# A change to a kernel

A Trainium2 kernel in raw Bass. Each change is traced through the code before it is run; then its result is given, and at the end why.

## The inputs

From the reference program:

~~~python
kernel_name = 'mk_vit_tower_postln_d2_tok_img768_r4_66b065'
~~~

The reference program's inputs, by name, type and shape:

~~~text
x: float32 [32, 3, 84, 84]
L0_tok_conv_w: float32 [192, 3, 16, 16]
L0_tok_conv_b: float32 [192]
L0_tok_pos_table: float32 [1024, 192]
L0_attn_Wq: float32 [192, 48]
L0_attn_Wkv: float32 [192, 384]
L0_attn_Wproj: float32 [192, 192]
L0_attn_bproj: float32 [192]
L0_ffn_Wg: float32 [192, 8]
L0_ffn_W1: float32 [8, 192, 768]
L0_ffn_b1: float32 [8, 768]
L0_ffn_W2: float32 [8, 768, 192]
L0_ffn_b2: float32 [8, 192]
L1_attn_Wq: float32 [192, 384]
L1_attn_Wk: float32 [192, 384]
L1_attn_Wv: float32 [192, 192]
L1_attn_lambda_p: float32 [12, 1, 1]
L1_attn_Wo: float32 [192, 192]
L1_attn_bo: float32 [192]
L1_ffn_Wg: float32 [8, 192]
L1_ffn_bg: float32 [8]
L1_ffn_Wqkv: float32 [576, 192]
L1_ffn_bqkv: float32 [576]
L1_ffn_Wproj: float32 [192, 192]
L1_ffn_bproj: float32 [192]
L1_ffn_A: float32 [8, 16, 192]
L1_ffn_ba: float32 [8, 16]
L1_ffn_Bm: float32 [8, 576, 16]
L1_ffn_bb: float32 [8, 576]
~~~

## The kernel

This version passes the check below. Parts that the changes do not touch are left out, as marked.

~~~python
from contextlib import ExitStack
import concourse.bass as bass
from concourse import mybir
F32 = mybir.dt.float32
F32R = mybir.dt.float32r
BF16 = mybir.dt.bfloat16
I32 = mybir.dt.int32
ALU = mybir.AluOpType
ACT = mybir.ActivationFunctionType
AX = mybir.AxisListType
B, CIN, IMG, PATCH = 32, 3, 84, 16
SIDE = 32
NB = IMG // PATCH
N = NB * NB
T = B * N
C = 192
CA, CB = 128, C - 128
KP = CIN * PATCH * PATCH
KCH = KP // 128
TT = (T + 127) // 128
TP = TT * 128
PAIRS = (TT + 1) // 2
IG = 4
G = B // IG
GT = IG * N
HALF = T // 2
EPS = 1e-5
E, HID = 8, 768
HC = HID // 128
TOPK = 2
PICKS = TOPK * TT
NBLK = (TOPK * T - E) // 128 + E
NDYN = NBLK - E
THR = (T - 1) // 128
WBUF, XBUF, YBUF = 7, 4, 3
# ... lines 36 to 39 left out
HALF_HC = HC // 2
# ... lines 41 to 44 left out
WC = 256
# ... lines 46 to 54 left out
MOEC = [("tri", 128), ("every", 128), ("iota128", 128), ("ids", 3 * PICKS), ("thr", THR), ("before", (E + 1) * E), ("over", E),
# ... lines 56 to 62 left out
def rows(t):
    return min(128, T - 128 * t)
def view(ap, dims):
    return bass.AP(tensor=ap.tensor, offset=ap.offset, ap=[list(ap.ap[0])] + [list(d) for d in dims])
def build(nc, io):
    with ExitStack() as ctx:
        def sb(name, shape, dt=F32, scope=ctx):
            return scope.enter_context(nc.sbuf_tensor(name, shape, dt))
        def sem(name):
            return ctx.enter_context(nc.semaphore(name))
        ps = ctx.enter_context(nc.psum_tensor("ps", [128, 8, 512], F32))
# ... lines 74 to 76 left out
        def col(pack, cols, name, r0=0, r1=None):
            at = 0
# ... lines 79 to 88 left out
        tri, every, iota128, ids = (col(moec_h, MOEC[:4], n) for n in ("tri", "every", "iota128", "ids"))
        thresholds, before, over_base = (col(moec, MOEC, n) for n in ("thr", "before", "over"))
        iota_blk, spare_row = (col(moec, MOEC, n) for n in ("iota_blk", "spare_row"))
# ... lines 92 to 121 left out
        gates = sb("gates", [128, G, E])
        pick_at = sb("pick_at", [128, 2, PICKS])
        s0 = view(h_tok[:, 0, 0:1], [[16 * D0, 2], [D0, 16], [1, D0]])
        e0 = view(x_tok[:, 0, 0:1], [[16 * D0, 2], [D0, 16], [1, D0]])
# ... lines 126 to 131 left out
        o0 = sb("o0", [128, 2 * T], scope=early)
        a0T = sb("a0T", [128, 16, 128], scope=early)
        pat_hi = sb("pat_hi", [128, 2, WC + T], F32R, scope=early)
        pat_lo = sb("pat_lo", [128, 2, CA + T], F32R, scope=early)
# ... lines 136 to 139 left out
        ob = sb("ob", [CB + 1, T], scope=late)
# ... lines 141 to 155 left out
        ffn = ExitStack()
        w1t = sb("w1t", [128, 4, WCOLS], scope=ffn)
        with ExitStack() as first:
            pat = sb("pat", [128, KCH, C + T], scope=first)
# ... lines 160 to 168 left out
        w1t_top = sb("w1t_top", [128, 1, WCOLS], scope=ffn)
        over_cmp = sb("over_cmp", [128, E * THR], scope=ffn)
        over_count = sb("over_count", [128, E], scope=ffn)
        over_part = sb("over_part", [128, E + 1, E], scope=ffn)
        over_at = sb("over_at", [128, E + 1], scope=ffn)
        over_to = sb("over_to", [128, E], scope=ffn)
        places = sb("places", [128, 2, TT, E], scope=ffn)
        picked = sb("picked", [128, TOPK, TT, E], scope=ffn)
        pick_mask = sb("pick_mask", [128, TT, E], BF16, scope=ffn)
# ... lines 178 to 187 stand in the diff
        unused = sb("unused", [128, NBLK], scope=ffn)
        from_row = sb("from_row", [128, NBLK], I32, scope=ffn)
        to_row = sb("to_row", [128, NBLK], I32, scope=ffn)
        xs = sb("xs", [128, XBUF, C], scope=ffn)
        xga = sb("xga", [CA, 2, 128], scope=ffn)
        xgb = sb("xgb", [128, 2, 128], scope=ffn)
        hid = sb("hid", [128, 2, HID], scope=ffn)
        ys = sb("ys", [128, YBUF, C], scope=ffn)
        y2 = sb("y2", [128, TT, TOPK, C], scope=ffn)
        ffn.close()
        k_bd = sb("k_bd", [128, 3, HQ, T])
        x_hi = sb("x_hi", [CA, T], F32R)
        x_lo = sb("x_lo", [CA, T], F32R)
        xt_hi = sb("xt_hi", [128, T], F32R)
        xt_lo = sb("xt_lo", [128, T], F32R)
# ... lines 203 to 205 left out
        oa = sb("oa", [CA, T])
# ... lines 207 to 213 left out
        gathered = [sem(f"gathered{b}") for b in range(XBUF)]
# ... lines 215 to 241 left out
        centre_ready, shift_back_ready = sem("centre_ready"), sem("shift_back_ready")
        veps_ready, rstd_ready = sem("veps_ready"), sem("rstd_ready")
        x_ready = sem("x_ready")
        dve_chain = sem("dve_chain")
        x_cast, x_split, x_twice = sem("x_cast"), sem("x_split"), sem("x_twice")
        logits_ready, logits_read = sem("logits_ready"), sem("logits_read")
        shift_ready, gexp_ready, gates_ready = sem("shift_ready"), sem("gexp_ready"), sem("gates_ready")
        gT_ready = sem("gT_ready")
# ... lines 250 to 255 stand in the diff
        z_ready, hid_done = sem("z_ready"), sem("hid_done")
        y_ready, ys_done = sem("y_ready"), sem("ys_done")
        y2_half = sem("y2_half")
        wqk_cast, wqk_split = sem("wqk_cast"), sem("wqk_split")
        lam_ready = sem("lam_ready")
        ch_act, ch_dve = sem("ch_act"), sem("ch_dve")
        v_ready, v_flat, v_placed = sem("v_ready"), sem("v_flat"), sem("v_placed")
        e_scaled = sem("e_scaled")
        qk_ready, qk_act, qk_dve = sem("qk_ready"), sem("qk_act"), sem("qk_dve")
        s1_ready, s1_shifted, s1_exp = sem("s1_ready"), sem("s1_shifted"), sem("s1_exp")
        p1_ready, p1T_ready, p1T_done = sem("p1_ready"), sem("p1T_ready"), sem("p1T_done")
        o1_ready, o1_done = sem("o1_ready"), sem("o1_done")
        hw_ready, hwT_ready, hw_done = sem("hw_ready"), sem("hwT_ready"), sem("hw_done")
        def wait(eng, s, value):
            if not isinstance(value, int) or value > 0:
# ... lines 271 to 276 stand in the diff
            return view(sum_out(t), [[RUN, 3], [1, CB]])
        def in_runs(x):
            return x.rearrange("p (r c) -> p r c", r=3)
        def spread(dst, src, j):
            whole = 512 // N
            cut = 512 - whole * N
            if j == 0:
                return [(view(dst[:, 0:1], [[32, whole], [1, N]]), view(src[:, 0:1], [[N, whole], [1, N]])),
                        (dst[:, 32 * whole:32 * whole + cut], src[:, whole * N:512])]
            rest = N - cut
            return [(dst[:, 32 * whole + cut:32 * whole + N], src[:, 0:rest]),
                    (view(dst[:, 32 * (whole + 1):32 * (whole + 1) + 1], [[32, B - whole - 1], [1, N]]),
                     view(src[:, rest:rest + 1], [[N, B - whole - 1], [1, N]]))]
        def dense(x):
            return x.rearrange("p (b n) -> p b n", n=N)
        def unpadded(x):
            return view(x[:, 0:1], [[32, B], [1, N]])
        QK_ORDER = [("k", 0), ("q", 0), ("k", 1), ("q", 1), ("k", 2), ("q", 2)]
        QK_BANKS = [[0, 1, 4, 6, 0, 1], [6, 7, 6, 7, 6, 7]]
        FF_ORDER = [("k", 0), ("kq", 1), ("q", 0)]
# ... lines 297 to 300 left out
        def images(x, n):
            return view(x[:, 32 * HALF_IMG * n:32 * HALF_IMG * n + 1], [[32, HALF_IMG], [1, N]])
# ... lines 303 to 314 left out
        def queries_out(quad, n):
            par, a = quad // 2, quad % 2
            rr = slice(32 * quad, 32 * quad + 32)
            return (q0[rr, par, a, 8 * n:8 * n + 8, :],
                    view(ps[rr, 6 + n, N * par:N * par + 1], [[2 * N, 8], [1, N]]))
        def slotted(x, n):
            return view(x[:, 16 * B * n:16 * B * n + 1], [[32, B // 2], [1, N]])
        def dense_half(x, n):
            return view(x[:, HALF * n:HALF * n + 1], [[N, B // 2], [1, N]])
# ... lines 324 to 330 left out
        def reorder(h, half):
            pairs = []
            for rr in range(4):
                n0 = (rr - 2 * h * N) % 4
                count = len(range(n0, 2 * N, 4))
                src = ps[32 * h:32 * h + D0, O0_BANK[half], n0:n0 + 1]
                at = 2 * HALF * half + (2 * h * N + n0) // 4
# ... lines 338 to 348 left out
        def _(sp):
# ... lines 350 to 379 left out
            sp.wait_ge(expert_ready, 1)
# ... lines 381 to 383 left out
            for b in range(YBUF):
                sp.wait_ge(scattered[b], 16 * len(range(b, NBLK, YBUF)))
# ... lines 386 to 396 left out
        def _(pool):
            count = {}
            def fill(ap, value, s):
                pool.memset(ap, value).then_inc(s, 1)
                count[s] = count.get(s, 0) + 1
                pool.wait_ge(s, count[s])
# ... lines 403 to 428 left out
            for r in range(3):
                pool.wait_ge(inv_ready, r + 1)
                wait(pool, a0T_ready, r - 1)
                for gg in range(2):
                    out, part, inv = weighted0(r, gg)
                    ins = pool.tensor_tensor(out, part, inv, ALU.mult)
                ins.then_inc(a0_ready, 1)
                pool.wait_ge(a0_ready, r + 1)
            def rsqrt(layer, pairs=range(PAIRS)):
                for pair in pairs:
                    ts = slice(2 * pair, min(2 * pair + 2, TT))
# ... lines 440 to 442 left out
                    if layer == 0:
                        pool.tensor_tensor(shift_back[:, ts], neg_mean[:, ts], rstd[:, ts], ALU.mult).then_inc(shift_back_ready, 1)
# ... lines 445 to 455 left out
            def gather(j):
                b = j % XBUF
                if j >= XBUF:
                    pool.wait_ge(xs_turned, j - XBUF + 1)
                pool.indirect_dma_start(xs[:, b, :], None, io["x_rows"], bass.IndirectOffsetOnAxis(from_row[:, j:j + 1], 0)).then_inc(gathered[b], 16)
            def scatter(j):
                b = j % YBUF
                pool.wait_ge(ys_done, j + 1)
                pool.indirect_dma_start(io["y_rows"], bass.IndirectOffsetOnAxis(to_row[:, j:j + 1], 0), ys[:, b, :], None).then_inc(scattered[b], 16)
            pool.wait_ge(rows_out, 16 * PAIRS)
            pool.wait_ge(from_ready, 1)
            for j in range(XBUF + 2):
# ... lines 468 to 473 stand in the diff
                if 1 <= j < 9:
                    fill(v_bd[:, B // 8 * (j - 1):B // 8 * j, :, :], 0.0, vbd_zero)
                if j == 9:
                    split_wqk_heads()
                if j == 10:
                    split_wqk_ends()
                if j == 11:
                    fill(p1[:, :, :, :, N:32], 0.0, vbd_zero)
# ... lines 482 to 490 left out
            pool.wait_ge(y_ready, NBLK)
# ... lines 492 to 503 left out
            def place_values(call, n, first, last):
# ... lines 505 to 508 left out
                for k in range(first, last):
                    i, h = k // HQ, k % HQ
                    src = view(v_f[32 * i:32 * i + 32, 4 * n, 16 * h:16 * h + 1], [[C, 4], [64, 3], [1, 16]])
                    dst = view(v_bd[32 * h:32 * h + 32, 4 * n * IG + i, 0, 16 * h:16 * h + 1], [[IG * C, 4], [64, 3], [1, 16]])
                    pool.tensor_copy(dst, src).then_inc(v_placed, 1)
                    pool.wait_ge(v_placed, 32 * call + 16 * n + k + 1)
            def add_sets(g):
# ... lines 516 to 518 left out
                blk = e1[:, g % 2, :, :].rearrange("p (a b c) m -> p a b c m", a=2, b=3)
                pool.tensor_tensor(p1[:, g % 2, 0:2, :, 0:N], blk[:, :, 0], blk[:, :, 1], ALU.add)
                pool.tensor_tensor(p1[:, g % 2, 2, :, 0:N], blk[:, 0, 2], blk[:, 1, 2], ALU.add).then_inc(p1_ready, 1)
# ... lines 522 to 547 left out
        def _(pe):
# ... lines 549 to 551 left out
            def to_channels(layer, first, tiles):
                for t in tiles:
                    n = rows(t)
                    at = 128 * (t % 4)
# ... lines 556 to 562 left out
                    pe.transpose(ps[0:CB, first + 2 + t // 4, at:at + n], x_tok[0:n, t, CA:C], ident[0:n, 0:n]).then_inc(xT_ready, 1)
# ... lines 564 to 568 left out
            for k in range(KCH):
# ... lines 570 to 580 left out
                for n in range(2):
# ... lines 582 to 584 left out
                    mm = pe.matmul(ps[:, 2 + n, 0:HALF], hi[:, CA:WC], lo[:, tok], start=False, stop=final)
                    if final:
                        mm.then_inc(conv_done, 1)
                    elif n:
                        mm.then_inc(chunk_done, 1)
# ... lines 590 to 612 left out
            def keys_by_values(g):
                pe.wait_ge(kv_act, g + 1)
                pe.wait_ge(kv_dve, g + 1)
                for a in range(2):
                    at = IG * D0 * (2 * (g % 2) + a)
                    for h in range(HG0):
                        mm = pe.matmul(ps[32 * h:32 * h + 32, g // 2, at:at + IG * D0], k0[:, g, HG0 * a + h, :],
                                       v0[:, g % 4, HG0 * a + h, :, :], start=True, stop=True)
                mm.then_inc(s0_ready, 1)
            def turn_a0(r):
# ... lines 623 to 629 left out
                for j in range(4):
                    mm = pe.transpose(ps[:, 4 + r % 2, 128 * j:128 * j + 128],
                                      a0[:, r % 2, j // 2, 2 * (j % 2):2 * (j % 2) + 2, :, :], ident)
                mm.then_inc(a0T_ready, 1)
            def by_queries(r):
# ... lines 635 to 640 left out
                for j in range(4):
                    mm = pe.matmul(ps[:, O0_BANK[r // 2] + r % 2, 4 * N * j:4 * N * j + 4 * N], a0T[:, 4 * r + j, :],
                                   q0[:, :, :, 4 * r + j, :].rearrange("p a b t -> p (a b) t"), start=True, stop=True)
                if r % 2:
                    mm.then_inc(o0_ready, 1)
# ... lines 646 to 650 left out
            def project0(t):
                n = rows(t)
                for s in range(2):
                    mm = pe.matmul(sum_out(t), view(o0[:, 256 * t + s:256 * t + s + 1], [[2, n]]), wp0[:, s, :],
                                   start=False, stop=(s == 1), skip_group_check=True)
                mm.then_inc(proj_ready, 1)
# ... lines 657 to 659 left out
            def gate_projection():
                pe.wait_ge(centred, 2)
                for s in range(2):
                    part, out = slice(128 * s, 128 * s + 128), ps[:, 7, 488 + E * s:488 + E * s + E]
                    pe.matmul(out, wp0ta[:, part], res_a[:, LOGIT_AT:RES_A], start=True, stop=False)
                    mm = pe.matmul(out, wp0tb[:, part], res_b[:, 0:E], start=False, stop=True)
                mm.then_inc(wp_gated, 1)
# ... lines 667 to 695 left out
            for t in range(TT):
                half = 1 if 128 * t + rows(t) <= HALF else 2
# ... lines 698 to 704 left out
            for t in range(TT - 1):
                pe.matmul(ps[:, RANK_BANK, E * (t + 1):E * (TT + 1)].rearrange("p (t e) -> p t e", e=E), every, view(pick_mask[:, t, :], [[0, TT - t], [1, E]]),
                          start=(t == 0), stop=False, skip_group_check=True)
            pe.matmul(ps[:, RANK_BANK, 0:E * (TT - 1)], tri, pick_mask[:, 0:TT - 1, :], start=False, stop=False, skip_group_check=True)
            n = rows(TT - 1)
            pe.matmul(ps[:, RANK_BANK, E * (TT - 1):E * TT], tri[0:n, :], pick_mask[0:n, TT - 1, :], start=False, stop=False, skip_group_check=True)
            pe.matmul(ps[:, RANK_BANK, E * TT:E * (TT + 1)], every[0:n, :], pick_mask[0:n, TT - 1, :], start=False, stop=True, skip_group_check=True).then_inc(ranks_ready, 1)
            keep_busy(1, 6, 384)
            for i in range(PICKS):
# ... lines 714 to 720 stand in the diff
                pe.wait_ge(gathered[j % XBUF], 16 * (j // XBUF + 1))
                wait(pe, xg_done, 3 * (j - 1))
                bank = XT_BANK[j % 2]
                pe.transpose(ps[:, bank, 0:128], xs[:, j % XBUF, 0:CA], ident)
                pe.transpose(ps[0:CB, bank, 128:256], xs[:, j % XBUF, CA:C], ident).then_inc(xs_turned, 1)
            def block_free(j):
                pe.wait_ge(w_in[j % WBUF], 16 * (j // WBUF + 1))
                wait(pe, hid_done, j - 1)
            def block_heads(j, opens):
                w = weights(j)
                pe.wait_ge(xg_done, 3 * j + 1)
                for k in range(HC):
                    mm = pe.matmul(hidden_out(j, k), w[:, 128 * k:128 * k + 128], xga[:, j % 2, :],
                                   start=(opens and k % HALF_HC == 0), stop=not opens, skip_group_check=True)
                return mm
            def block_tails(j, opens):
                w = weights(j)
                pe.wait_ge(xg_done, 3 * (j + 1))
                for k in range(HALF_HC):
                    tail = slice(TAIL_AT + 128 * k, TAIL_AT + 128 * k + 128)
                    pe.matmul(hidden_out(j, k), w[0:CB, tail], xgb[0:CB, j % 2, :], start=(opens and k == 0), stop=not opens, skip_group_check=True)
                    mm = pe.matmul(hidden_out(j, HALF_HC + k), w[CB:128, tail], xgb[CB:128, j % 2, :], start=(opens and k == 0), stop=not opens, skip_group_check=True)
                return mm
            def block_out(j):
# ... lines 745 to 756 stand in the diff
                block_heads(j, True)
                if j == 0:
                    turn_rows(1)
                block_tails(j, False).then_inc(z_ready, 1)
                block_free(j + 1)
                block_tails(j + 1, True)
                block_heads(j + 1, False).then_inc(z_ready, 1)
                if j + 2 < NBLK:
                    turn_rows(j + 2)
# ... lines 766 to 771 stand in the diff
                    out = ps[:, V_BANKS[call][n][(g % 4) // 2], 256 * (g % 2):256 * (g % 2) + C]
                    x, w = terms[k]
                    mm = pe.matmul(out, padded(x, g), w, start=(k == 0 and g % 2 == 0), stop=(k == len(terms) - 1), skip_group_check=True)
                return mm
            def scores(call, g, slots):
                if g >= 2:
                    pe.wait_ge(s1_shifted, G * call + g - 1)
                for bank, slot, row, stack in slots:
                    for i in range(IG):
                        tok = GT * g + N * i
                        keys = k_bd[row:row + 64, stack, :, tok:tok + N]
                        at = tok - HALF * (g // 4)
                        mm = pe.matmul(ps[32 * i:32 * i + 32, 2 * (g % 2) + bank, 4 * N * slot:4 * N * slot + 4 * N],
                                       qT[row:row + 64, stack, g // 4, at:at + 32], keys, start=True, stop=True)
                mm.then_inc(s1_ready, 1)
            def turn(call, g):
# ... lines 788 to 791 left out
                for b in range(3):
                    mm = pe.transpose(ps[:, 4, 128 * b:128 * b + 128], p1[:, g % 2, b, :, :], ident[:, :])
                mm.then_inc(p1T_ready, 1)
            def times_v(call, g):
# ... lines 796 to 801 left out
                for b in range(3):
                    for i in range(IG):
                        rr = 64 * (b % 2)
                        at = (128 if b == 2 else 0) + N * i
                        mm = pe.matmul(ps[rr:rr + 64, 5, at:at + N], v_bd[:, IG * g + i, b, :],
                                       p1T[:, g % 2, b, 32 * i:32 * i + N], start=True, stop=True)
                mm.then_inc(o1_ready, 1)
            def project(call, t, wa, wb):
# ... lines 810 to 812 left out
                cols = slice(128 * t, 128 * t + rows(t))
                out = ps[0:rows(t), PROJ_BANKS[t // 2], (t % 2) * C:(t % 2) * C + C]
                pe.matmul(out, oa[:, cols], wa, start=True, stop=False)
                pe.matmul(out, ob[:, cols], wb, start=False, stop=True).then_inc(proj_ready, 1)
            def late_steps(call, slots, wa, wb):
                for step in range(4, G + 3):
                    if step < G + 2:
                        keep_busy(2 * (step % 2), 1, 384)
                    if step < G:
                        if step == 4:
                            pe.wait_ge(qk_act, [10, 14][call])
                        scores(call, step, slots)
# ... lines 825 to 841 left out
            def split_job(n, job):
                kind, stack = QK_ORDER[job]
                at = (2 * C if kind == "k" else 0) + 128 * stack
# ... lines 845 to 890 left out
            def adapters(gs):
                for g in gs:
                    pe.matmul(adapter_out(g), padded(xpa, g), wag2a, start=(g % 3 == 0), stop=False, skip_group_check=True)
                    mm = pe.matmul(adapter_out(g), padded(xpb[0:CB + 1], g), wag2b, start=False, stop=True, skip_group_check=True)
# ... lines 895 to 907 left out
            def turn_gates(n):
                for g in range(4 * n, 4 * n + 4):
                    mm = pe.transpose(ps[0:E, 6, 128 * (g % 4):128 * (g % 4) + 128], gates[:, g, :], ident)
                mm.then_inc(gT_ready, 1)
            def turn_adapted(n):
                for g in range(4 * n, 4 * n + 4):
                    mm = pe.transpose(ps[:, 7, 128 * (g % 4):128 * (g % 4) + 128], hw_tok[:, g, :], ident)
                mm.then_inc(hwT_ready, 1)
            pe.wait_ge(gates_ready, 2)
# ... lines 917 to 930 left out
            for k in range(3):
                mm = values(1, 0, second_v, k)
            mm.then_inc(v_ready, 1)
# ... lines 934 to 954 left out
            for k in range(3):
                mm = values(1, 1, second_v, k)
            mm.then_inc(v_ready, 1)
            late_steps(1, slots2, wp2a, wp2b)
        @block.scalar
        def _(act):
# ... lines 961 to 1094 left out
            def queries_done(stack, n, src):
                copy(qT[:, stack, n, 0:HALF], src).then_inc(qk_act, 1)
# ... lines 1097 to 1125 left out
            def split_out(n, job):
                kind, stack = QK_ORDER[job]
# ... lines 1128 to 1163 left out
            def product_out(n, job):
                kind, stack = FF_ORDER[job]
# ... lines 1166 to 1190 left out
        def _(dve):
            links = [0]
            def link(ins):
                links[0] += 1
                ins.then_inc(dve_chain, 1)
                dve.wait_ge(dve_chain, links[0])
            def over(ap, n):
                return bass.AP(tensor=ap.tensor, offset=ap.offset, ap=[list(d) for d in ap.ap] + [[0, n]])
            dve.memset(warm[:, :], 0.0).then_inc(warm_set, 1)
            dve.memset(minus_mean[:, :], -1.0 / C).then_inc(warm_set, 1)
            for k in range(KCH):
# ... lines 1202 to 1211 left out
                if k == 3:
                    dve.wait_ge(pos_in, 16)
                    for s, m in ((0, CA), (1, CB)):
                        dve.tensor_scalar(pos[0:m, s, :], pos_t[0:m, s, 0:N], pos_t[0:m, s, N:N + 1], None, ALU.add).then_inc(pos_ready, 1)
# ... lines 1216 to 1219 left out
            def x0_out(n):
# ... lines 1221 to 1224 left out
                dve.tensor_tensor(dense0(xpa[:, tok]), dense0(ps[:, n, 0:HALF]), again(CA, 0), ALU.add).then_inc(x0_done, 1)
# ... lines 1226 to 1228 left out
                dve.tensor_tensor(dense0(xpb[0:CB, tok]), dense0(xpb[0:CB, tok]), again(CB, 1), ALU.add).then_inc(tail_summed, 1)
                dve.wait_ge(tail_summed, n + 1)
                dve.tensor_tensor(xpb[0:CB, tok], xpb[0:CB, tok], ps[0:CB, 2 + n, 0:HALF], ALU.add).then_inc(x0_done, 1)
# ... lines 1232 to 1242 left out
            def shift0(r):
# ... lines 1244 to 1247 left out
                dve.tensor_tensor(s0[:, r % 2], round_of(r), over(st0[:, 0, :], D0), ALU.subtract).then_inc(s0_shifted, 1)
# ... lines 1249 to 1269 left out
            dve.tensor_tensor(res_a[:, LOGIT_AT:RES_A], ps[:, 7, 480:480 + E], wg0a, ALU.add).then_inc(centred, 1)
            dve.tensor_tensor(res_b[0:CB, 0:E], ps[0:CB, 7, 480:480 + E], wg0b[0:CB], ALU.add).then_inc(centred, 1)
# ... lines 1272 to 1302 left out
            def stats_of(layer, pair, first, res):
                t0, t1 = 2 * pair, min(2 * pair + 2, TT)
                n = rows(t0)
                if layer == 1:
                    dve.wait_ge(y2_in[pair], 16 * TOPK)
# ... lines 1308 to 1316 left out
                else:
                    dve.wait_ge(proj_ready, (layer - (layer > 1)) * TT + t1)
                    dve.tensor_tensor(h_tok[0:n, t0:t1, :], ps[0:n, first, 0:(t1 - t0) * C].rearrange("p (t c) -> p t c", c=C),
                                      res[0:n, t0:t1, :], ALU.add).then_inc(summed, 1)
# ... lines 1321 to 1330 left out
                dve.tensor_scalar(veps[:, t0:t1], mv[:, t0:t1, 1], EPS, None, ALU.add).then_inc(veps_ready, 1)
            def normalized(layer, pair):
                dve.wait_ge(rstd_ready, PAIRS * layer + pair + 1)
                for t in range(2 * pair, min(2 * pair + 2, TT)):
                    n = rows(t)
                    dve.tensor_scalar(x_tok[0:n, t, :], h_tok[0:n, t, :], mv[0:n, t, 0:1], rstd[0:n, t:t + 1],
                                      ALU.subtract, ALU.mult).then_inc(x_ready, 1)
# ... lines 1338 to 1343 left out
            def two_picks():
                raw = view(ps[:, 2, LOGIT_AT:LOGIT_AT + 1], [[256, TT], [1, E]])
                W = lambda k: gate_w[:, k, 0:TT, :]
                S = lambda k: gate_s[:, k, 0:TT]
                grid = view(iota8[:, 0:1], [[0, TT], [1, E]])
                dve.wait_ge(proj_ready, TT)
                link(dve.tensor_reduce(S(0), raw, AX.X, ALU.max))
                dve.tensor_tensor(W(0), raw, over(S(0), E), ALU.subtract).then_inc(logits_read, 1)
                dve.wait_ge(logits_read, 1)
                link(dve.scalar_tensor_tensor(W(7), W(0), 0.0, grid, ALU.is_ge, ALU.mult))
                link(dve.tensor_reduce(S(2), W(7), AX.X, ALU.min))
                link(dve.tensor_tensor(W(3), grid, over(S(2), E), ALU.is_equal))
                link(dve.scalar_tensor_tensor(W(5), W(3), -3.0e38, W(0), ALU.mult, ALU.add))
                link(dve.tensor_reduce(S(1), W(5), AX.X, ALU.max))
                link(dve.tensor_tensor(W(6), W(5), over(S(1), E), ALU.is_equal))
                link(dve.tensor_tensor(W(7), W(6), grid, ALU.mult))
                link(dve.tensor_reduce(S(3), W(7), AX.X, ALU.min))
                link(dve.tensor_tensor(W(4), grid, over(S(3), E), ALU.is_equal))
                dve.tensor_tensor(pick_mask[:, :, :], W(3), W(4), ALU.add).then_inc(picks_ready, 1)
            def pick_gates():
                W = lambda k: gate_w[:, k, 0:TT, :]
                S = lambda k: gate_s[:, k, 0:TT]
                dve.wait_ge(gexp_ready, 1)
                link(dve.tensor_reduce(S(4), W(2), AX.X, ALU.add))
                link(dve.reciprocal(S(5), S(4)))
                link(dve.tensor_tensor(W(7), W(2), over(S(5), E), ALU.mult))
                link(dve.tensor_tensor(W(6), W(3), W(4), ALU.add))
                dve.tensor_tensor(gates[:, 0:TT, :], W(7), W(6), ALU.mult).then_inc(gates_ready, 1)
# ... lines 1372 to 1375 left out
            def gating(n, factor):
                tiles = G
                W = lambda k: gate_w[:, k, 0:tiles, :]
                S = lambda k: gate_s[:, k, 0:tiles]
                grid = view(iota8[:, 0:1], [[0, tiles], [1, E]])
                dve.wait_ge(logits_ready, 1)
                for g0, k in ((0, 3), (3, 3), (6, 2)):
                    ins = dve.tensor_copy(gate_w[:, 0, g0:g0 + k, :], view(adapter_out(g0)[:, 128:129], [[128 + E, k], [1, E]]))
                ins.then_inc(logits_read, 1)
                dve.wait_ge(logits_read, 2)
                link(dve.tensor_reduce(S(0), W(0), AX.X, ALU.max))
                dve.tensor_tensor(W(1), W(0), over(S(0), E), ALU.subtract).then_inc(shift_ready, 1)
                for pick in range(2):
                    src, top, hot = W(0) if pick == 0 else W(5), S(pick), W(3 + pick)
                    if pick:
                        link(dve.scalar_tensor_tensor(W(5), W(3), -3.0e38, W(0), ALU.mult, ALU.add))
                        link(dve.tensor_reduce(S(1), W(5), AX.X, ALU.max))
                    link(dve.tensor_tensor(W(6), src, over(top, E), ALU.is_equal))
                    link(dve.tensor_tensor(W(7), W(6), grid, ALU.mult))
                    link(dve.tensor_reduce(S(2 + pick), W(7), AX.X, ALU.min))
                    link(dve.tensor_tensor(hot, grid, over(S(2 + pick), E), ALU.is_equal))
                link(dve.tensor_tensor(W(6), W(3), W(4), ALU.add))
                dve.wait_ge(gexp_ready, n + 1)
                link(dve.tensor_reduce(S(4), W(2), AX.X, ALU.add))
                link(dve.reciprocal(S(5), S(4)))
                link(dve.tensor_tensor(W(7), W(2), over(S(5), E), ALU.mult))
                dve.scalar_tensor_tensor(gates[:, 0:tiles, :], W(7), factor, W(6), ALU.mult, ALU.mult).then_inc(gates_ready, 1)
            dve.wait_ge(ranks_ready, 1)
# ... lines 1404 to 1444 stand in the diff
                bank = XT_BANK[j % 2]
                dve.tensor_copy(xga[:, j % 2, :], ps[:, bank, 0:128]).then_inc(xg_done, 1)
                for r0 in (0, CB):
# ... lines 1448 to 1457 stand in the diff
                dve.tensor_tensor(ys[:, j % YBUF, :], ps[:, Y_BANK[j % 2], 0:C], weights(j)[:, B2_AT:B2_AT + C], ALU.add).then_inc(ys_done, 1)
            for half in (range(2), range(2, PAIRS)):
                for pair in half:
                    stats_of(1, pair, None, x_tok)
                for pair in half:
                    normalized(1, pair)
            def keys_out(bank, stack, n):
                src = ps[:, bank, 0:HALF]
                dve.tensor_tensor(k_bd[:, stack, :, n * HALF:n * HALF + HALF], view(src, [[0, HQ], [1, HALF]]),
                                  over(head_mask1[:, :], HALF), ALU.mult).then_inc(qk_dve, 1)
# ... lines 1468 to 1480 left out
            for bank, slot, h in ((0, 1, 0), (1, 1, 4), (1, 2, 8)):
                link(dve.tensor_scalar(lam[:, bank, slot, :], lam_exp[:, h:h + HQ], -1.0, None, ALU.mult))
            def attention(call, two_sets):
                def shift(g):
# ... lines 1485 to 1487 left out
                    if two_sets:
                        parts = [(0, 24, view(ps[:, first, 0:1], [[512, 2], [N, 12], [1, N]]))]
                    else:
                        parts = [(0, 8, view(ps[:, first, 0:1], [[N, 8], [1, N]])), (8, 12, view(ps[:, first + 1, 0:1], [[N, 4], [1, N]]))]
                    for a, b, src in parts:
# ... lines 1493 to 1499 left out
                        link(dve.tensor_reduce(top2, src, AX.X, ALU.max))
                        ins = dve.tensor_tensor(s, src, over(top2, N), ALU.subtract)
                    ins.then_inc(s1_shifted, 1)
                def norm(g):
# ... lines 1504 to 1508 left out
                    link(dve.tensor_reduce(total, e, AX.X, ALU.add))
                    link(dve.reciprocal(inv, total))
                    p = p1[:, g % 2]
                    if two_sets:
                        link(dve.tensor_tensor(coef, inv, lam[:, :, :, :].rearrange("p a b c -> p (a b c)"), ALU.mult))
                        dve.tensor_tensor(e, e, over(coef, N), ALU.mult).then_inc(e_scaled, 1)
                    else:
# ... lines 1516 to 1519 left out
                        dve.tensor_tensor(p[:, 1, :, 0:N], e[:, 8:12], over(inv[:, 8:12], N), ALU.mult).then_inc(p1_ready, 1)
# ... lines 1521 to 1532 left out
            def adapt(n):
                dve.wait_ge(gates_ready, 2)
# ... lines 1535 to 1549 left out
def kernel(**inputs):
# ... lines 1551 to 1555 left out
    x = a["x"][:, :, :crop, :crop].reshape(B, CIN, NB, PATCH, NB, PATCH)
    tok = np.arange(T)
    row = np.arange(128)
    at = np.arange(NB) * SIDE // NB
    pos = a["L0_tok_pos_table"].reshape(SIDE, SIDE, C)[at][:, at].reshape(N, C)
    def stacked(w):
        w = w.reshape(C, 2, C)
        return np.concatenate([w[:, 0, :128], w[:, 1, :128], w[:, 0, 128:], w[:, 1, 128:]], axis=1)
    def cut(w):
        return np.concatenate([w[..., :CA], w[..., C:C + CA], w[..., C + CA:2 * C], w[..., CA:C], w[..., 2 * C:]], axis=-1)
    def pack(rows, cols, parts):
        out = np.zeros((rows, sum(w for _, w in cols)), np.float32)
# ... lines 1568 to 1573 left out
    wq0 = np.zeros((C, 2, 2, 32), np.float32)
    wq0[:, :, :, :D0] = a["L0_attn_Wq"].reshape(C, 1, 2, D0)
    wp0 = np.zeros((4, 32, 2, C), np.float32)
    wp0[:, :D0] = a["L0_attn_Wproj"].reshape(2, 4, D0, C).transpose(1, 2, 0, 3)
    wp0[0, D0, 0] = a["L0_attn_bproj"]
    wp0 = wp0.reshape(128, 2, C)
    wp0_runs = np.zeros((128, 2, 3, RUN), np.float32)
    wp0_runs[..., :CB] = wp0.reshape(128, 2, 3, CB)
    wp0_t = wp0.transpose(2, 1, 0).reshape(C, 256)
    res_a = np.zeros((128, 2, RUN), np.float32)
    res_a[:, :, :CB] = np.eye(128).reshape(128, 2, CB)
    res_b = np.zeros((CB, RUN), np.float32)
    res_b[:, E:] = np.eye(CB)
    full = {
        "wkv0": a["L0_attn_Wkv"], "wq0": wq0.reshape(C, 128), "wg0": a["L0_ffn_Wg"],
        "wq1": stacked(a["L1_attn_Wq"]), "wk1": stacked(a["L1_attn_Wk"]), "wv1": a["L1_attn_Wv"],
        "wo1": a["L1_attn_Wo"], "wg2": a["L1_ffn_Wg"].T, "wa2": a["L1_ffn_A"].reshape(E * R, C).T,
        "wqkv": cut(a["L1_ffn_Wqkv"].T), "wp2": a["L1_ffn_Wproj"].T,
    }
    bias = {"wo1": a["L1_attn_bo"], "wg2": a["L1_ffn_bg"], "wa2": a["L1_ffn_ba"].reshape(-1),
# ... lines 1594 to 1596 left out
    top["wp0"] = [(0, wp0_runs.reshape(128, 2, 3 * RUN)[:, :, :LW].reshape(128, 2 * LW))]
    top["lam"] = [(0, np.broadcast_to(a["L1_attn_lambda_p"].reshape(1, H1), (128, H1)))]
    top["wbm"] = [(0, cut(a["L1_ffn_Bm"].transpose(0, 2, 1).reshape(E * R, 3 * C)))]
    low["wqkv"].append((96, cut(a["L1_ffn_bb"])))
    consts = {
        "ident": [(0, np.eye(128))],
        "mask1": [(0, row[:, None] % 64 // D1 == np.arange(HQ)[None, :])],
        "iota8": [(0, np.tile(np.arange(E) - E, (128, 1)))],
        "wp0ta": [(0, wp0_t[:CA])], "wp0tb": [(0, wp0_t[CA:])],
        "resa": [(0, res_a.reshape(128, RES_A))], "resb": [(0, res_b)],
    }
    everywhere = lambda v: [(0, np.broadcast_to(np.asarray(v, np.float32).reshape(1, -1), (128, np.size(v))))]
    e_of, blk = np.arange(E), np.arange(NBLK)
    first_id = np.concatenate([T * k + 128 * np.arange(TT) for k in range(TOPK)])
    moec = {
        "tri": [(0, row[:, None] < row[None, :])], "every": [(0, np.ones((128, 128)))],
# ... lines 1613 to 1621 stand in the diff
    b1 = a["L0_ffn_b1"].reshape(E, HC, 128).transpose(0, 2, 1)
    wt = np.concatenate([w1[:, :CA], tails, w2.reshape(E, HC, 128, C).transpose(0, 2, 1, 3).reshape(E, 128, HC * C), b1,
                         np.zeros((E, 128, B2_AT - B1_AT - HC), np.float32), np.broadcast_to(a["L0_ffn_b2"][:, None, :], (E, 128, C))], axis=2)
    pos_t = np.zeros((2, 128, N + 1), np.float32)
    for s, part in ((0, slice(0, CA)), (1, slice(CA, C))):
        m = part.stop - part.start
        pos_t[s, :m, :N], pos_t[s, :m, N] = pos.T[part], a["L0_tok_conv_b"][part]
    arrays = {
        "pat": np.concatenate([a["L0_tok_conv_w"].reshape(C, KP).T, x.transpose(1, 3, 5, 0, 2, 4).reshape(KP, T)], axis=1),
        "pos_t": pos_t.transpose(1, 0, 2).reshape(128, 2 * (N + 1)),
# ... lines 1632 to 1638 left out
    for name, v in arrays.items():
        feed[f"in_{name}"] = np.ascontiguousarray(v)
        io[name] = nc.dram_tensor(f"in_{name}", v.shape, F32, kind="ExternalInput").ap()
    io["x_rows"] = nc.dram_tensor("x_rows", (T, C), F32).ap()
    io["y_rows"] = nc.dram_tensor("y_rows", (TOPK * T + 128 * NBLK, C), F32).ap()
    io["out"] = nc.dram_tensor("out", (T, C), F32, kind="ExternalOutput").ap()
    build(nc, io)
    r = run(nc, [feed], core_ids=[0])
    return r.results[0]["out"].reshape(B, N, C)
~~~

## The check

Each version is built for the chip and then run in the instruction-level simulator with its race detector on. The run must end, and the outputs must be finite and agree with the reference within bounds. A version can fail by a data race, a semaphore race, a deadlock, NaN or inf, wrong values, a read of memory that it has not written, or a refusal by the build. The simulator fills memory that was never written with NaN and refuses most reads of bytes that still belong to an earlier tile.

## Change 1, to the kernel above

~~~diff
--- before.py
+++ after.py
@@ -178,10 +178,10 @@
         slots = sb("slots", [128, 2, PICKS], I32, scope=ffn)
         slot_row = sb("slot_row", [128, PICKS], BF16, scope=ffn)
         in_row = sb("in_row", [128, PICKS, 128], BF16, scope=ffn)
-        in_blk = sb("in_blk", [128, PICKS, NBLK], BF16, scope=ffn)
-        blk_ids = sb("blk_ids", [128, PICKS, NBLK, 3], BF16, scope=ffn)
+        in_blk = sb("in_blk", [128, PICKS * NBLK], BF16, scope=ffn)
+        blk_ids = sb("blk_ids", [128, PICKS * NBLK * 3], BF16, scope=ffn)
+        home = sb("home", [128, PICKS], scope=ffn)
         found = sb("found", [128, NBLK, 3], scope=ffn)
-        from_at = sb("from_at", [128, NBLK], scope=ffn)
         blk_cmp = sb("blk_cmp", [128, NDYN, E], scope=ffn)
         blk_sum = sb("blk_sum", [128, NDYN], scope=ffn)
         blk_expert = sb("blk_expert", [128, NDYN], I32, scope=ffn)
@@ -250,6 +250,7 @@
         gT_dve = sem("gT_dve")
         picks_ready, ranks_ready = sem("picks_ready"), sem("ranks_ready")
         onehot_ready, ids_ready = sem("onehot_ready"), sem("ids_ready")
+        ranks_read, moved_ready = sem("ranks_read"), sem("moved_ready")
         from_ready, to_ready, expert_ready = sem("from_ready"), sem("to_ready"), sem("expert_ready")
         moec_cast = sem("moec_cast")
         xs_turned, xg_done = sem("xs_turned"), sem("xg_done")
@@ -271,6 +272,15 @@
                 eng.wait_ge(s, value)
         TURN = {2: 0, 3: 1}
         RANK_BANK, IDS_BANK = 6, 7
+        HOME, MOVED = slice(0, E), slice(E, NBLK)
+        def ids_out(blks):
+            return ps[:, IDS_BANK, 0:3 * E] if blks == HOME else ps[:, 4, 256:256 + 3 * NDYN]
+        def one_hot_of(blks):
+            n = blks.stop - blks.start
+            return in_blk[:, PICKS * blks.start:PICKS * blks.stop].rearrange("p (i b) -> p i b", b=n)
+        def ids_of(blks):
+            n = blks.stop - blks.start
+            return blk_ids[:, 3 * PICKS * blks.start:3 * PICKS * blks.stop].rearrange("p (i b v) -> p i b v", b=n, v=3)
         def sum_out(t):
             return ps[0:rows(t), 2 + t // 2, 256 * (t % 2):256 * (t % 2) + LW]
         def sum_of(t):
@@ -468,6 +478,9 @@
                 gather(j)
             pool.wait_ge(to_ready, 1)
             for j in range(NBLK):
+                if j + XBUF + 2 == E:
+                    pool.wait_ge(from_ready, 2)
+                    pool.wait_ge(to_ready, 2)
                 if j + XBUF + 2 < NBLK:
                     gather(j + XBUF + 2)
                 scatter(j)
@@ -714,7 +727,7 @@
                 if i % TT == 0:
                     pe.wait_ge(onehot_ready, i // TT + 1)
                 n = rows(i % TT)
-                mm = pe.matmul(ps[:, IDS_BANK, 0:3 * NBLK], in_row[0:n, i, :], blk_ids[0:n, i, :, :].rearrange("p b v -> p (b v)"), start=(i == 0), stop=(i == PICKS - 1))
+                mm = pe.matmul(ids_out(HOME), in_row[0:n, i, :], ids_of(HOME)[0:n, i, :, :].rearrange("p b v -> p (b v)"), start=(i == 0), stop=(i == PICKS - 1))
             mm.then_inc(ids_ready, 1)
             keep_busy(1, 4, 384)
             def turn_rows(j):
@@ -745,12 +758,19 @@
                 w = weights(j)
                 pe.wait_ge(hid_done, j + 1)
                 if j == 0:
-                    pe.wait_ge(from_ready, 1)
+                    pe.wait_ge(ranks_read, 1)
+                    pe.wait_ge(to_ready, 1)
                 wait(pe, ys_done, j - 1)
                 for k in range(HC):
                     mm = pe.matmul(ps[:, Y_BANK[j % 2], 0:C], hid[:, j % 2, 128 * k:128 * k + 128], w[:, OUT_AT + C * k:OUT_AT + C * k + C],
                                    start=(k == 0), stop=(k == HC - 1))
                 mm.then_inc(y_ready, 1)
+            def moved_ids():
+                pe.wait_ge(moved_ready, 1)
+                for i in range(PICKS):
+                    n = rows(i % TT)
+                    mm = pe.matmul(ids_out(MOVED), in_row[0:n, i, :], ids_of(MOVED)[0:n, i, :, :].rearrange("p b v -> p (b v)"), start=(i == 0), stop=(i == PICKS - 1))
+                mm.then_inc(ids_ready, 1)
             turn_rows(0)
             for j in range(0, NBLK, 2):
                 block_free(j)
@@ -766,6 +786,8 @@
                     turn_rows(j + 3)
                 block_out(j)
                 block_out(j + 1)
+                if j == 0:
+                    moved_ids()
             keep_busy(2, 10, 384)
             def values(call, n, terms, k):
                 for g in range(4 * n, 4 * n + 4):
@@ -1404,41 +1426,57 @@
             rank = ps[:, RANK_BANK, 0:TT * E].rearrange("p (t e) -> p t e", e=E)
             totals = ps[:, RANK_BANK, TT * E:(TT + 1) * E]
             hot = gate_w[:, 3:5, 0:TT, :]
-            link(dve.tensor_tensor(over_cmp[:, :].rearrange("p (e m) -> p e m", m=THR), over(totals, THR), view(thresholds, [[0, E], [1, THR]]), ALU.is_gt))
-            link(dve.tensor_reduce(over_count[:, :], over_cmp[:, :].rearrange("p (e m) -> p e m", m=THR), AX.X, ALU.add))
-            link(dve.tensor_tensor(over_part[:, :, :], view(over_count[:, :], [[0, E + 1], [1, E]]), before.rearrange("p (i n) -> p i n", i=E + 1), ALU.mult))
-            link(dve.tensor_reduce(over_at[:, :], over_part[:, :, :], AX.X, ALU.add))
-            link(dve.scalar_tensor_tensor(over_to[:, :], over_at[:, 0:E], 128.0, over_base, ALU.mult, ALU.add))
-            link(dve.scalar_tensor_tensor(places[:, 0], rank, 128.0, view(over_to[:, :], [[0, TT], [1, E]]), ALU.is_ge, ALU.mult))
-            link(dve.tensor_tensor(places[:, 1], rank, places[:, 0], ALU.add))
-            link(dve.tensor_tensor(picked[:, :, :, :], hot, view(places[:, 1, 0, 0:1], [[0, TOPK], [1, TT * E]]).rearrange("p k (t e) -> p k t e", e=E), ALU.mult))
-            link(dve.tensor_reduce(pick_at[:, 0, :].rearrange("p (k t) -> p k t", k=TOPK), picked[:, :, :, :], AX.X, ALU.add))
             first_e = gate_s[:, 2:4, 0:TT]
-            link(dve.scalar_tensor_tensor(slots[:, 0, :].rearrange("p (k t) -> p k t", k=TOPK), first_e, 128.0,
-                                          pick_at[:, 0, :].rearrange("p (k t) -> p k t", k=TOPK), ALU.mult, ALU.add))
-            link(dve.tensor_scalar(slots[:, 1, :], slots[:, 0, :], 7, None, ALU.arith_shift_right))
+            as_picks = lambda x: x.rearrange("p (k t) -> p k t", k=TOPK)
+            def slots_of(ranks):
+                link(dve.tensor_tensor(picked[:, :, :, :], hot, view(ranks, [[0, TOPK], [1, TT * E]]).rearrange("p k (t e) -> p k t e", e=E), ALU.mult))
+                link(dve.tensor_reduce(as_picks(pick_at[:, 0, :]), picked[:, :, :, :], AX.X, ALU.add))
+                link(dve.scalar_tensor_tensor(as_picks(slots[:, 0, :]), first_e, 128.0, as_picks(pick_at[:, 0, :]), ALU.mult, ALU.add))
+                link(dve.tensor_scalar(slots[:, 1, :], slots[:, 0, :], 7, None, ALU.arith_shift_right))
+            def ids_in(blks, at):
+                n = blks.stop - blks.start
+                link(dve.tensor_tensor(one_hot_of(blks), over(at, n), view(iota_blk[:, blks], [[0, PICKS], [1, n]]), ALU.is_equal))
+                return dve.tensor_tensor(ids_of(blks), over(one_hot_of(blks), 3), view(ids, [[3, PICKS], [0, n], [1, 3]]), ALU.mult)
+            def rows_found(blks, count):
+                n = blks.stop - blks.start
+                dve.wait_ge(ids_ready, count)
+                got = ids_out(blks).rearrange("p (b v) -> p b v", v=3)
+                link(dve.tensor_copy(found[:, blks, :], got))
+                dve.tensor_tensor(from_row[:, blks], found[:, blks, 0], found[:, blks, 1], ALU.add).then_inc(from_ready, 1)
+                link(dve.scalar_tensor_tensor(unused[:, blks], found[:, blks, 2], 0.0, spare_row[:, blks], ALU.is_equal, ALU.mult))
+                link(dve.tensor_tensor(unused[:, blks], unused[:, blks], found[:, blks, 0], ALU.add))
+                dve.scalar_tensor_tensor(to_row[:, blks], unused[:, blks], -2048.0, found[:, blks, 2], ALU.add, ALU.add).then_inc(to_ready, 1)
+            slots_of(ps[:, RANK_BANK, 0:1])
+            link(dve.scalar_tensor_tensor(as_picks(home[:, :]), as_picks(pick_at[:, 0, :]), 128.0, first_e, ALU.is_lt, ALU.mult))
             link(dve.scalar_tensor_tensor(slot_row[:, :], slots[:, 1, :], -128.0, slots[:, 0, :], ALU.mult, ALU.add))
-            link(dve.tensor_tensor(in_blk[:, :, :], over(slots[:, 1, :], NBLK), view(iota_blk, [[0, PICKS], [1, NBLK]]), ALU.is_equal))
-            dve.tensor_tensor(blk_ids[:, :, :, :], over(in_blk[:, :, :], 3), view(ids, [[3, PICKS], [0, NBLK], [1, 3]]), ALU.mult)
+            ids_in(HOME, home[:, :])
             for k in range(TOPK):
                 part = slice(TT * k, TT * k + TT)
                 dve.tensor_tensor(in_row[:, part, :], over(slot_row[:, part], 128), view(iota128, [[0, TT], [1, 128]]), ALU.is_equal).then_inc(onehot_ready, 1)
             dve.wait_ge(rstd_ready, PAIRS)
             dve.tensor_tensor(gate_w[:, 1, 0:TT, :], gate_w[:, 0, 0:TT, :], over(rstd[:, :], E), ALU.mult).then_inc(shift_ready, 1)
-            dve.wait_ge(ids_ready, 1)
-            link(dve.tensor_copy(found[:, :, :], ps[:, IDS_BANK, 0:3 * NBLK].rearrange("p (b v) -> p b v", v=3)))
-            link(dve.scalar_tensor_tensor(from_at[:, :], found[:, :, 0], -1.0, found[:, :, 1], ALU.add, ALU.add))
-            dve.tensor_scalar(from_row[:, :], from_at[:, :], 0.0, None, ALU.max).then_inc(from_ready, 1)
-            link(dve.scalar_tensor_tensor(unused[:, :], found[:, :, 0], 0.0, spare_row, ALU.is_equal, ALU.mult))
-            link(dve.tensor_tensor(unused[:, :], unused[:, :], found[:, :, 0], ALU.add))
-            dve.scalar_tensor_tensor(to_row[:, :], unused[:, :], -1.0, found[:, :, 2], ALU.add, ALU.add).then_inc(to_ready, 1)
-            link(dve.tensor_tensor(blk_cmp[:, :, :], view(over_at[:, 1:E + 1], [[0, NDYN], [1, E]]), over(iota_blk[:, E:NBLK], E), ALU.is_le))
-            link(dve.tensor_reduce(blk_sum[:, :], blk_cmp[:, :, :], AX.X, ALU.add))
-            dve.tensor_scalar(blk_expert[:, :], blk_sum[:, :], float(E - 1), None, ALU.min).then_inc(expert_ready, 1)
-            pick_gates()
-            dve.wait_ge(gates_ready, 1)
-            link(dve.tensor_tensor(picked[:, :, :, :], hot, view(gates[:, 0, 0:1], [[0, TOPK], [1, TT * E]]).rearrange("p k (t e) -> p k t e", e=E), ALU.mult))
-            dve.tensor_reduce(pick_at[:, 1, :].rearrange("p (k t) -> p k t", k=TOPK), picked[:, :, :, :], AX.X, ALU.add)
+            rows_found(HOME, 1)
+            def move_overflow():
+                link(dve.tensor_tensor(over_cmp[:, :].rearrange("p (e m) -> p e m", m=THR), over(totals, THR), view(thresholds, [[0, E], [1, THR]]), ALU.is_gt))
+                link(dve.tensor_reduce(over_count[:, :], over_cmp[:, :].rearrange("p (e m) -> p e m", m=THR), AX.X, ALU.add))
+                link(dve.tensor_tensor(over_part[:, :, :], view(over_count[:, :], [[0, E + 1], [1, E]]), before.rearrange("p (i n) -> p i n", i=E + 1), ALU.mult))
+                link(dve.tensor_reduce(over_at[:, :], over_part[:, :, :], AX.X, ALU.add))
+                link(dve.scalar_tensor_tensor(over_to[:, :], over_at[:, 0:E], 128.0, over_base, ALU.mult, ALU.add))
+                link(dve.scalar_tensor_tensor(places[:, 0], rank, 128.0, view(over_to[:, :], [[0, TT], [1, E]]), ALU.is_ge, ALU.mult))
+                dve.tensor_tensor(places[:, 1], rank, places[:, 0], ALU.add).then_inc(ranks_read, 1)
+                dve.wait_ge(ranks_read, 1)
+                slots_of(places[:, 1, 0, 0:1])
+                ids_in(MOVED, slots[:, 1, :]).then_inc(moved_ready, 1)
+            def moved_rows():
+                rows_found(MOVED, 2)
+                link(dve.tensor_tensor(blk_cmp[:, :, :], view(over_at[:, 1:E + 1], [[0, NDYN], [1, E]]), over(iota_blk[:, E:NBLK], E), ALU.is_le))
+                link(dve.tensor_reduce(blk_sum[:, :], blk_cmp[:, :, :], AX.X, ALU.add))
+                dve.tensor_scalar(blk_expert[:, :], blk_sum[:, :], float(E - 1), None, ALU.min).then_inc(expert_ready, 1)
+            def gates_of_picks():
+                pick_gates()
+                dve.wait_ge(gates_ready, 1)
+                link(dve.tensor_tensor(picked[:, :, :, :], hot, view(gates[:, 0, 0:1], [[0, TOPK], [1, TT * E]]).rearrange("p k (t e) -> p k t e", e=E), ALU.mult))
+                dve.tensor_reduce(as_picks(pick_at[:, 1, :]), picked[:, :, :, :], AX.X, ALU.add)
             def turned(j):
                 dve.wait_ge(xs_turned, j + 1)
                 wait(dve, z_ready, j - 1)
@@ -1448,10 +1486,14 @@
                     dve.tensor_copy(xgb[r0:r0 + CB, j % 2, :], ps[0:CB, bank, 128:256]).then_inc(xg_done, 1)
             turned(0)
             turned(1)
+            move_overflow()
             for j in range(NBLK):
                 if j % 2 == 0 and j + 2 < NBLK:
                     turned(j + 2)
                     turned(j + 3)
+                if j == 2:
+                    moved_rows()
+                    gates_of_picks()
                 dve.wait_ge(y_ready, j + 1)
                 if j >= YBUF:
                     dve.wait_ge(scattered[j % YBUF], 16 * (j // YBUF))
@@ -1613,9 +1655,9 @@
         "iota128": everywhere(row), "thr": everywhere(128 * np.arange(1, THR + 1)),
         "before": everywhere(e_of[None, :] < np.arange(E + 1)[:, None]),
         "over": everywhere(128 * (E - 1 - e_of)), "iota_blk": everywhere(blk - E),
-        "ids": [(0, np.stack([np.broadcast_to(row[:, None] + 1, (128, PICKS)), np.broadcast_to(first_id % T, (128, PICKS)),
-                              np.broadcast_to(first_id, (128, PICKS))], axis=-1).reshape(128, -1))],
-        "spare_row": [(0, TOPK * T + 1 + 128 * blk[None, :] + row[:, None])],
+        "ids": [(0, np.stack([np.broadcast_to(row[:, None], (128, PICKS)), np.broadcast_to(first_id % T, (128, PICKS)),
+                              np.broadcast_to(first_id + 2048, (128, PICKS))], axis=-1).reshape(128, -1))],
+        "spare_row": [(0, 2048 + TOPK * T + 128 * blk[None, :] + row[:, None])],
     }
     w1, w2 = a["L0_ffn_W1"], a["L0_ffn_W2"]
     tails = w1[:, CA:].reshape(E, CB, 2, HID // 2).transpose(0, 2, 1, 3).reshape(E, 128, HID // 2)
~~~

### Trace

1. Hunks in diff order.
 - Buffers: `in_blk` and `blk_ids` become flat, `home` [128,14] is new, `from_at` goes.
 - Semaphores: `ranks_read` and `moved_ready` are new.
 - Helpers: `HOME` = blocks 0..7, `MOVED` = 8..19. `ids_out` gives bank 7 columns 0:24, or bank 4 columns 256:292.
 - Pool: waits `from_ready`, `to_ready` ≥ 2 before gather 8.
 - PE: the ids matmul covers HOME only. `block_out(0)` waits `ranks_read` and `to_ready` instead of `from_ready`. `moved_ids` follows `block_out(1)`.
 - DVE: home ids come first, `move_overflow` after `turned(1)`, `moved_rows` and the gates at j = 2.
 - Constants: `ids` loses its +1 and gains 2048; `spare_row` is shifted to match.

2. Constants: NB = 5, N = 25, T = 800, TT = 7, PICKS = 14, NBLK = 1592//128 + 8 = 20, NDYN = 12. Flat `blk_ids` is 840 elements: HOME takes 0:336 and MOVED 336:840. `in_blk` is 280: 0:112 and 112:280. The halves are disjoint and fill the buffers exactly.

3. Does the home block number come out right? `home` is `(pick_at < 128) * first_e`, with `first_e` in -8..-1. An overflowing pick gives 0, which matches no HOME entry of `iota_blk` (-8..-1). A pick below 128 gives e-8, its own block. `pick_at` is written by the linked reduce and `home` by a link before `ids_in` reads it. Correct.

4. Does the moved half agree with `in_row`, which is built once from plain ranks? Moving adds 128·(over_at + 7 - e), a multiple of 128, so rank mod 128 is unchanged. The moved block for rank 128 is over_at, as `iota_blk` 0..11 expects. Unmoved picks have negative blocks and match nothing there. `slots` and `picked` are reused after linked readers.

5. Are the new ids exact in BF16? `first_id + 2048` runs from 2048 to 2048+800+768 = 3616. BF16 spacing there is 16, and 800, 128 and 2048 are multiples of 16. Rows 0..127 and 128t are exact. An occupied place gives from = row + 128t and to = row + first_id. An empty place gives from = 0 and to = 1600 + 128·blk + row, at most 1600+2559 = 4159 in 4160 rows. Values and bounds hold.

6. Is `ids_in(HOME, ...)` visible to PE with no increment of its own? The two `in_row` instructions follow it on DVE and increment `onehot_ready`. The Trainium skill calls the VectorE queue strict FIFO. `moved_ready` sits on the MOVED multiply itself, so that handover is direct.

7. Are banks 6 and 7 free at `block_out(0)`? Its waits suggest that Y uses the rank and ids banks. The last rank read is the `places[:, 1]` add, carrying `ranks_read`; `totals` was read earlier through a link. `to_ready` 1 follows the linked copy of `found` from bank 7. Both banks are covered.

8. Can the new waits cycle? `move_overflow` waits only on DVE's own chain. `block_out(0)` and `(1)` need no `ys_done`. `moved_ids` needs `moved_ready`, given before DVE's loop. At j = 2 DVE runs `turned(4)` and `turned(5)`, needing `xs_turned` 5 and 6 and `z_ready` 3 and 4, all PE work after `moved_ids` that needs `xg_done` 12 at most. Then `ids_ready` 2 is already met. Pool reaches gather 8 at j = 2, after gathers 6 and 7, and `from_ready` 2 comes from DVE j = 2, which needs only rows up to 5 and ys 0 and 1. `expert_ready` precedes the dynamic weights and, behind them, the waits on `scattered`, as far as printed lines show. No cycle appears. Each new semaphore has one incrementing engine.

9. What else lives in bank 4 during the expert loop? `XT_BANK` and the body of `hidden_out` are left out. A count helps: HALF_HC = 3 chunks of 128 per bank gives two hidden banks per block, four for two parities; transposes need two and Y two. With Y in 6 and 7, bank 4 is either a hidden bank, whose chunk 2 covers columns 256:384, or a transpose bank, where 0:256 are used. The chosen columns 256:292 fit the transpose case.

10. Is `moved_ids` ordered after DVE's reads of that bank? PE order is `turn_rows(2)`, `turn_rows(3)`, `block_out(0)`, `block_out(1)`, `moved_ids`. Its own wait is
 `pe.wait_ge(moved_ready, 1)`
 and that increment precedes `turned(2)` and `turned(3)` on DVE. `turn_rows(3)` waits `xg_done` 6, covering `turned(0)` and `turned(1)` only. `block_out(1)` adds `hid_done` 2 and no `ys_done`. No wait therefore puts the copies
 `dve.tensor_copy(xga[:, j % 2, :], ps[:, bank, 0:128])`
 for j = 2 or 3 before the PE writes to 256:292. The columns differ, but the skill's PSUM page says that two engines on one bank and quadrant collide even at disjoint columns. `moved_ready` even releases PE just as DVE starts `turned(2)`.

11. Is the reverse side closed? `rows_found(MOVED, 2)` reads bank 4 after `turned(5)`. `turn_rows(6)` waits `xg_done` 15, which is `turned(4)`, already done before that read; gather 6 is not gated by `from_ready` 2. `block_out(4)` waits `ys_done` 3, but it stands after `turn_rows(6)`. For the other parity, `turn_rows(7)` waits `xg_done` 18, `turned(5)`, also before the read. So the next transpose into bank 4 may overlap the copy into `found`. In the hidden-bank case the later hidden matmuls would overwrite 256:292 itself, with still less ordering. This stays open.

12. Do the delayed gates disturb anything? `shift_ready` is still incremented early, `gexp_ready` is waited for inside `pick_gates`, and `pick_at[:, 1]` is rewritten before the layer-1 statistics. Closed.

13. Weighing: arithmetic, indices, banks 6 and 7 and the wait graph hold. The open fault is bank 4: `moved_ids` against `turned(2)` or `turned(3)`, and the `found` copy against the next transpose. Bytes are disjoint if bank 4 is a transpose bank, so a byte-only detector could let it through; a bank-level one should report it. The forecast is a PSUM bank race, with moderate doubt because `XT_BANK` is left out.

Verdict before the run: it fails with a data race (chance of passing: 45 in 100).

### Result

The version failed with a data race.

~~~text
PsumBankConflict: PSUM bank conflict (core 0): PE WRITE(ps) and the earlier DVE READ(ps) both use PSUM bank 4, partitions 0-31, and nothing orders them: the earlier instruction is DVE instruction #164 and engine PE is only synchronized with DVE instructions through #161.
Prior Instruction I-3507 : DVE TensorCopy out=[dt.float32@xgb_set+16384:[[256, 64], [1, 128]]] in=[dt.float32@ps_set+2176:[[4096, 64], [1, 128]]]  update:S[xg_done]++1
Current Instruction I-1247 :  PE Matmult wait:S[moved_ready]>=1 out=[dt.float32@ps_set+2304:[[4096, 128], [1, 36]]] in=[dt.bfloat16@blk_ids_set+336:[[840, 128], [1, 36]], dt.bfloat16@in_row_set:[[1792, 128], [1, 128]]] start_tensor_calc=True stop_tensor_calc=False tile_size=(128, 128) tile_position=(0, 0) 
~~~

## Trying a fix

Steps 10 and 11 found both sides. PE Matmult I-1247 starts at element 2304, bank 4 column 256; DVE read I-3507, #164, starts at 2176 in the same bank and is the last copy of `turned(2)`, `xg_done` 9. `moved_ready` orders PE only through #161. The later `found` copy needs its own wait before `turn_rows(6)`.

~~~diff
--- before.py
+++ after.py
@@ -732,4 +732,6 @@
             keep_busy(1, 4, 384)
             def turn_rows(j):
+                if j == 6:
+                    pe.wait_ge(from_ready, 2)
                 pe.wait_ge(gathered[j % XBUF], 16 * (j // XBUF + 1))
                 wait(pe, xg_done, 3 * (j - 1))
@@ -768,4 +770,5 @@
             def moved_ids():
                 pe.wait_ge(moved_ready, 1)
+                pe.wait_ge(xg_done, 9)
                 for i in range(PICKS):
                     n = rows(i % TT)
~~~

`xg_done` 9 puts all of `turned(2)` before `moved_ids`. `from_ready` 2 follows the linked copy out of bank 4, so `turn_rows(6)` cannot meet it; `turn_rows(4)` already precedes it through `xs_turned` 5. Neither wait closes a cycle: DVE reaches them with rows up to 3 and 5 turned. Transposes use columns 0:256 and leave the ids intact. The remaining risk is a left-out weight load or Scalar line that conflicts with the delayed `expert_ready` or gates. Chance of passing: 86 in 100.

The patched version passed the check.

The run confirms that both waits together pass; neither wait was tested alone, so no run shows that the one in `turn_rows(6)` is needed, and the patched version was not run on a chip. The patch cures the fault: PE waits for `turned(2)`, later for the `from_row` add. "rows up to 3 and 5 turned" overstates the first: `xg_done` 9 needs `xs_turned` 3, so rows up to 2.

## Why change 1 failed

The rule is the one that the skill's PSUM page gives and the check enforces: two engines in one bank and quadrant need an order between them, even at disjoint columns. Before the change all the ids went to bank 7, and `block_out(0)` waited for `from_ready`, which followed the copy into `found`. The transposes' own `xg_done` waits knew nothing of a second user of their bank. On a chip, overlap in time raises `PSUM_COLLISION` and can give wrong reads, so harm is possible (not run).

The trace in hindsight. The forecast was right, and step 10 decided it with the reported cause. Step 9 rested on the left-out `XT_BANK` and on elimination; the addresses in the message settle that bank 4 is the transpose bank for even blocks. That `turned(3)` uses another bank follows from the patched run: `xg_done` 9 leaves its reads unordered against `moved_ids`, and the check passed. Step 7 inferred the Y banks from the waits, and step 6 takes completion from queue order, which the cited FIFO sentence alone does not give. The doubt in step 13, whether the checker goes by bank or by bytes, is settled: by bank. Step 11's second fault recounts correctly, but no message reported it. The patched version orders it.

To carry over. When a matmul result is placed in unused columns of a PSUM bank that another pipeline also uses, check that every two accesses by different engines to the same bank and 32-partition quadrant are ordered, before the write and after the read-out, whatever the columns.
